# A change to a kernel

A Trainium2 kernel in raw Bass. Each change is traced through the code before it is run; then its result is given, and at the end why.

## The inputs

From the reference program:

~~~python
kernel_name = 'mk_cond_resid_d1_seqx_r4_3d6235'
_drawn_inputs = setup_inputs
def setup_inputs(seed: int=0):
    np.random.seed(seed)
    _w = jnp.asarray
    def _rec_inputs():
        import jax
        import jax.numpy as jnp
        _rk = jax.random.key(seed)
        x = -0.000125 + 0.9999 * jax.random.normal(jax.random.fold_in(_rk, 1), (64, 64, 1024), jnp.float32)
        _lenS = 64 - jax.random.randint(jax.random.fold_in(_rk, 7), (64,), 0, max(1, 64 // 4) + 1, jnp.int32)
        _lenS2 = 64 - jax.random.randint(jax.random.fold_in(_rk, 8), (64,), 0, max(1, 64 // 4) + 1, jnp.int32)
        itok_B_3_7 = jax.random.randint(jax.random.fold_in(_rk, 11), (64,), 3, 8, jnp.int32)
        return (x, itok_B_3_7)
    x, itok_B_3_7 = _rec_inputs()
    def _L0_cond_setup():
        import jax, jax.numpy as jnp
        import numpy as np
        RANK = 16
        ALPHA = 16.0
        SCALING = ALPHA / RANK
        N_ADAPTERS = 8
        IN_F = 1024
        OUT_F = 1024
        BATCH = 4
        SEQ = 512
        key = jax.random.key(seed)
        kx, ka, kb, ki = jax.random.split(key, 4)
        x = jax.random.normal(kx, (BATCH, SEQ, IN_F), dtype=jnp.float32)
        A = jax.random.normal(ka, (N_ADAPTERS, OUT_F, RANK), dtype=jnp.float32) * 0.02
        B = jax.random.normal(kb, (N_ADAPTERS, RANK, IN_F), dtype=jnp.float32) * 0.02
        adapter_ids = jax.random.randint(ki, (BATCH,), 0, N_ADAPTERS, dtype=jnp.int32)
        return {'x': x, 'A': A, 'B': B, 'adapter_ids': adapter_ids}
    _L0_cond_all = _L0_cond_setup()
    _L0_cond_in = {k: v for k, v in _L0_cond_all.items() if k in ('A', 'B')}
    del _L0_cond_all
    return {'x': x, 'itok_B_3_7': itok_B_3_7, 'L0_cond_A': _L0_cond_in['A'], 'L0_cond_B': _L0_cond_in['B']}
def setup_inputs(seed=0):
    import zlib
    import numpy as np
    out = dict(_drawn_inputs(seed))
    spreads = {}
    factors = {}
    for name, (base, spread) in spreads.items():
        noise = np.random.default_rng([zlib.crc32(name.encode()), seed]).standard_normal(out[name].shape)
        drawn = base * np.exp(spread * noise) if base else spread * noise
        out[name] = jnp.asarray(drawn.astype(out[name].dtype))
    for name, factor in factors.items():
        out[name] = (out[name] * factor).astype(out[name].dtype)
    return out
~~~

## The kernel

This version passes the check below.

~~~python
from contextlib import ExitStack
import numpy as np
import concourse.bass as bass
from concourse import mybir
def lora_kernel(nc: bass.Bass, x: bass.AP, ids: bass.AP, a_in: bass.AP, b_in: bass.AP, out: bass.AP):
    F32, F32R, I32 = mybir.dt.float32, mybir.dt.float32r, mybir.dt.int32
    ALU = mybir.AluOpType
    SEQS, SEQ, D = x.shape
    ADAPTERS, RANK, _ = b_in.shape
    P = 128
    CHUNKS = D // P
    PER_TILE = P // SEQ
    DUO_SEQS = 2 * PER_TILE
    DUOS = SEQS // DUO_SEQS
    TILES = 2 * DUOS
    BANK = 512
    HALF = CHUNKS // 2
    HALVES = D // BANK
    J = BANK // P
    QUAD = 2 * RANK
    K_UP = 4 * RANK
    UNITS = 4
    B_UNITS = 2
    A_BANKS = 4
    A_BY_ACT = (1, 3, 5, 7)
    A_BY_DVE = (0, 2, 4, 6)
    B_HOME, A_HOME, PARTS_HOME = TILES - 1, TILES - 2, TILES - 6
    B_OWN = CHUNKS * RANK
    rows = x.rearrange("s t d -> (s t) d").rearrange("(n p) d -> p n d", p=P)
    out_rows = out.rearrange("s t d -> (s t) d").rearrange("(n p) d -> p n d", p=P)
    LOADS = [(0, 1), (1, 2)] + [(t, t + 2) for t in range(2, TILES, 2)]
    LOAD_OF = {tile: n for n, (first, end) in enumerate(LOADS) for tile in range(first, end)}
    ctx = ExitStack()
    with ctx:
        def sb(name, shape, dt=F32):
            return ctx.enter_context(nc.sbuf_tensor(name, shape, dt))
        def pb(name, shape):
            return ctx.enter_context(nc.psum_tensor(name, shape, F32))
        def sem(name):
            return ctx.enter_context(nc.semaphore(name))
        x_all = sb("x_all", [P, TILES, D])
        id_row = sb("id_row", [1, SEQS], I32)
        b_table = sb("b_table", [P, ADAPTERS * B_OWN])
        a_table = sb("a_table", [P, ADAPTERS * BANK], F32R)
        ident = sb("ident", [P, P])
        x_t = [sb(f"x_t{i}", [P, CHUNKS, 2, P]) for i in range(2)]
        b_duo = [sb(f"b_duo{i}", [P, DUO_SEQS, CHUNKS, QUAD]) for i in range(2)]
        bx_parts = [sb(f"bx_parts{i}", [P, DUO_SEQS, P], F32R) for i in range(2)]
        a_duo = [sb(f"a_duo{i}", [P, DUO_SEQS, BANK], F32R) for i in range(2)]
        b_nat = x_all[:, B_HOME, :]
        a_nat = x_all[:, A_HOME, :].rearrange("p (a h j r) -> p a h j r", a=ADAPTERS, h=HALVES, j=J)
        a_parts = (x_all[:, PARTS_HOME:A_HOME, :].rearrange("p n d -> p (n d)")
                   .rearrange("p (a j h e t r) -> p a j h e t r", a=ADAPTERS, j=J, h=HALVES, e=2, t=2))
        t_bank = [pb(f"t_bank{i}", [P, BANK]) for i in range(2)]
        bx_bank = [pb(f"bx_bank{i}", [P, BANK]) for i in range(2)]
        y_banks = [pb(f"y_banks{i}", [P, D]) for i in range(2)]
        ids_loaded = sem("ids_loaded")
        a_loaded = sem("a_loaded")
        b_loaded = sem("b_loaded")
        x_loaded = [sem(f"x_loaded{n}") for n in range(len(LOADS))]
        stored = sem("stored")
        ident_steps = sem("ident_steps")
        parts_zeroed = sem("parts_zeroed")
        a_high_act = sem("a_high_act")
        a_high_dve = sem("a_high_dve")
        a_rest_dve = sem("a_rest_dve")
        a_rest_act = sem("a_rest_act")
        t_filled = sem("t_filled")
        t_copied = sem("t_copied")
        a_filled = sem("a_filled")
        a_copied_act = sem("a_copied_act")
        a_copied_dve = sem("a_copied_dve")
        a_gathered = sem("a_gathered")
        b_gathered = sem("b_gathered")
        bx_done = sem("bx_done")
        high_done = sem("high_done")
        rest_done = sem("rest_done")
        parts_done = sem("parts_done")
        y_filled = sem("y_filled")
        y_drained = sem("y_drained")
        block = ctx.enter_context(nc.Block())
        def a_bank(a):
            half = a % A_BANKS // 2
            return y_banks[a % 2][:, half * BANK:(half + 1) * BANK]
        def a_part(h, copy, part):
            return a_parts[:, :, :, h, copy, part, :]
        def a_rounded(h, copy, part):
            return a_part(h, copy, part).bitcast(F32R)
        def a_row(a):
            return a_table[:, a * BANK:(a + 1) * BANK]
        def own_tokens(duo, first_row, end_row):
            blocks = (bx_parts[duo % 2][first_row:end_row, :, :]
                      .rearrange("k (t s) (b n) -> k t (s b) n", t=2, b=PER_TILE))
            return blocks[:, :, 0::PER_TILE + 1, :]
        @block.sync
        def _(sp):
            sp.dma_start(a_nat.rearrange("p a h j r -> p a (h j r)"),
                         a_in.rearrange("a (p h j) r -> p a (h j r)", h=HALVES, j=J)).then_inc(a_loaded, 16)
            for n, (first, end) in enumerate(LOADS):
                if end > PARTS_HOME:
                    sp.wait_ge(a_filled, ADAPTERS)
                sp.dma_start(x_all[:, first:end, :], rows[:, first:end, :]).then_inc(x_loaded[n], 16)
            for tile in range(TILES):
                sp.wait_ge(y_drained, tile + 1)
                sp.dma_start(out_rows[:, tile, :], x_all[:, tile, :]).then_inc(stored, 16)
            sp.wait_ge(stored, 16 * TILES)
        @block.gpsimd
        def _(pool):
            nc.gpsimd.memset(ident[:, :], 0.0).then_inc(ident_steps, 1)
            pool.wait_ge(ident_steps, 1)
            nc.gpsimd.affine_select(out=ident[:, :], in_=ident[:, :], compare_op=ALU.not_equal, fill=1.0,
                                    base=0, pattern=[[-1, P]], channel_multiplier=1).then_inc(ident_steps, 1)
            for i in range(2):
                nc.gpsimd.memset(bx_parts[i][:, :, :].bitcast(F32), 0.0).then_inc(parts_zeroed, 1)
            pool.wait_ge(ids_loaded, 16)
            def adapters_of(duo):
                return nc.values_load_multi_w_load_instructions(
                    id_row[0:1, duo * DUO_SEQS:(duo + 1) * DUO_SEQS], engines=[pool.engine],
                    min_val=0, max_val=ADAPTERS - 1,
                    skip_runtime_bounds_check_because="the ids are indices of the adapters")[1]
            def gather_b(duo, adapters):
                if duo >= 2:
                    pool.wait_ge(bx_done, duo - 1)
                    pool.wait_ge(parts_done, duo - 1)
                for k in range(DUO_SEQS):
                    last = nc.gpsimd.tensor_copy(b_duo[duo % 2][:, k, :, :].rearrange("p c (e r) -> p c e r", e=2),
                                                 b_table[:, bass.ds(adapters[k] * B_OWN, B_OWN)]
                                                 .rearrange("p (c r) -> p c r", c=CHUNKS).unsqueeze(2)
                                                 .to_broadcast([P, CHUNKS, 2, RANK]))
                last.then_inc(b_gathered, 1)
            def gather_a(duo, adapters):
                if duo >= 2:
                    pool.wait_ge(y_filled, 2 * (duo - 1))
                    pool.wait_ge(parts_done, duo)
                for k in range(DUO_SEQS):
                    last = nc.gpsimd.tensor_copy(a_duo[duo % 2][:, k, :],
                                                 a_table[:, bass.ds(adapters[k] * BANK, BANK)])
                last.then_inc(a_gathered, 1)
            def double_parts(duo):
                pool.wait_ge(rest_done, duo + 1)
                pool.wait_ge(a_gathered, duo + 1)
                nc.gpsimd.tensor_copy(own_tokens(duo, K_UP, 2 * K_UP),
                                      own_tokens(duo, 0, K_UP)).then_inc(parts_done, 1)
            pool.wait_ge(t_copied, B_UNITS)
            here = adapters_of(0)
            gather_b(0, here)
            for duo in range(DUOS):
                if duo + 1 < DUOS:
                    after = adapters_of(duo + 1)
                    gather_b(duo + 1, after)
                if duo == 0:
                    pool.wait_ge(a_copied_act, len(A_BY_ACT))
                    pool.wait_ge(a_copied_dve, len(A_BY_DVE))
                gather_a(duo, here)
                double_parts(duo)
                here = after
        @block.tensor
        def _(pe):
            pe.wait_ge(ident_steps, 2)
            pe.wait_ge(b_loaded, 16)
            for unit in range(B_UNITS):
                for c in range(HALF):
                    last = nc.tensor.transpose(t_bank[unit][:, c * P:(c + 1) * P],
                                               b_nat[:, (unit * HALF + c) * P:(unit * HALF + c + 1) * P], ident[:, :])
                last.then_inc(t_filled, 1)
            def a_unit(a):
                if a == 0:
                    pe.wait_ge(a_high_act, HALVES)
                    pe.wait_ge(a_rest_act, 1)
                    pe.wait_ge(a_rest_dve, HALVES + 1)
                before = a - A_BANKS
                if before in A_BY_ACT:
                    pe.wait_ge(a_copied_act, A_BY_ACT.index(before) + 1)
                if before in A_BY_DVE:
                    pe.wait_ge(a_copied_dve, A_BY_DVE.index(before) + 1)
                filled = a_bank(a).rearrange("k (p j) -> k p j", j=J)
                for j in range(J):
                    part_rows = a_parts[:, a, j, :, :, :, :].rearrange("p h e t r -> p (h e t r)")
                    last = nc.tensor.transpose(filled[:, :, j], part_rows, ident[:, :])
                last.then_inc(a_filled, 1)
            def transpose_unit(duo, unit):
                tile, half = unit // 2, unit % 2
                pe.wait_ge(x_loaded[LOAD_OF[2 * duo + tile]], 16)
                pe.wait_ge(t_copied, B_UNITS + UNITS * duo + unit - 1)
                for c in range(HALF):
                    at = (half * HALF + c) * P
                    last = nc.tensor.transpose(t_bank[unit % 2][:, c * P:(c + 1) * P],
                                               x_all[:, 2 * duo + tile, at:at + P], ident[:, :])
                last.then_inc(t_filled, 1)
            def down(duo, first, end):
                if first == 0:
                    pe.wait_ge(b_gathered, duo + 1)
                    if duo >= 2:
                        pe.wait_ge(rest_done, duo - 1)
                pe.wait_ge(t_copied, B_UNITS + UNITS * duo + (3 if end <= HALF else 4))
                for c in range(first, end):
                    for k in range(DUO_SEQS):
                        tile, s = k // PER_TILE, k % PER_TILE
                        last = nc.tensor.matmul(bx_bank[duo % 2][k * QUAD:(k + 1) * QUAD, 0:SEQ],
                                                b_duo[duo % 2][:, k, c, :],
                                                x_t[duo % 2][:, c, tile, s * SEQ:(s + 1) * SEQ],
                                                start=(c == 0), stop=(c == CHUNKS - 1))
                if end == CHUNKS:
                    last.then_inc(bx_done, 1)
            def up(duo):
                pe.wait_ge(a_gathered, duo + 1)
                pe.wait_ge(parts_done, duo + 1)
                for tile in range(2):
                    if duo == 0:
                        pe.wait_ge(a_copied_act, len(A_BY_ACT))
                        pe.wait_ge(a_copied_dve, len(A_BY_DVE))
                    else:
                        pe.wait_ge(y_drained, 2 * (duo - 1) + tile + 1)
                    for s in range(PER_TILE):
                        for h in range(HALVES):
                            ranks = slice(h * K_UP, (h + 1) * K_UP)
                            k = tile * PER_TILE + s
                            last = nc.tensor.matmul(y_banks[tile][:, h * BANK:(h + 1) * BANK],
                                                    bx_parts[duo % 2][ranks, k, :], a_duo[duo % 2][ranks, k, :],
                                                    start=(s == 0), stop=(s == PER_TILE - 1))
                    last.then_inc(y_filled, 1)
            transpose_unit(0, 0)
            transpose_unit(0, 1)
            for a in range(A_BANKS):
                a_unit(a)
            transpose_unit(0, 2)
            transpose_unit(0, 3)
            for a in range(A_BANKS, ADAPTERS):
                a_unit(a)
            for duo in range(DUOS):
                if duo + 1 < DUOS:
                    transpose_unit(duo + 1, 0)
                    transpose_unit(duo + 1, 1)
                down(duo, 0, HALF)
                if duo + 1 < DUOS:
                    transpose_unit(duo + 1, 2)
                    transpose_unit(duo + 1, 3)
                down(duo, HALF, CHUNKS)
                if duo:
                    up(duo - 1)
            up(DUOS - 1)
        @block.scalar
        def _(act):
            act.dma_start(b_nat, b_in.rearrange("a r i -> (a r) i")).then_inc(b_loaded, 16)
            act.dma_start(id_row[:, :], ids.rearrange("(o s) -> o s", o=1)).then_inc(ids_loaded, 16)
            act.wait_ge(a_loaded, 16)
            for h in range(HALVES):
                nc.scalar.copy(a_rounded(h, 1, 0), a_nat[:, :, h, :, :]).then_inc(a_high_act, 1)
            act.wait_ge(a_rest_dve, 1)
            nc.scalar.copy(a_rounded(0, 1, 1), a_part(0, 0, 1)).then_inc(a_rest_act, 1)
            for unit in range(B_UNITS):
                act.wait_ge(t_filled, unit + 1)
                nc.scalar.copy(
                    b_table[:, :].rearrange("p (a c r) -> p c a r", a=ADAPTERS, c=CHUNKS)
                    [:, unit * HALF:(unit + 1) * HALF],
                    t_bank[unit][:, :].rearrange("p (c a r) -> p c a r", c=HALF, a=ADAPTERS)).then_inc(t_copied, 1)
            def copy_x(duo, unit):
                tile, half = unit // 2, unit % 2
                act.wait_ge(t_filled, B_UNITS + UNITS * duo + unit + 1)
                nc.scalar.copy(x_t[duo % 2][:, half * HALF:(half + 1) * HALF, tile, :],
                               t_bank[unit % 2][:, :].rearrange("p (c n) -> p c n", c=HALF)).then_inc(t_copied, 1)
            def copy_a(a):
                act.wait_ge(a_filled, a + 1)
                nc.scalar.copy(a_row(a), a_bank(a)).then_inc(a_copied_act, 1)
            def split_high(duo):
                act.wait_ge(bx_done, duo + 1)
                if duo < 2:
                    act.wait_ge(parts_zeroed, duo + 1)
                else:
                    act.wait_ge(y_filled, 2 * (duo - 1))
                for k in range(DUO_SEQS):
                    s = k % PER_TILE
                    last = nc.scalar.copy(bx_parts[duo % 2][0:QUAD, k, s * SEQ:(s + 1) * SEQ],
                                          bx_bank[duo % 2][k * QUAD:(k + 1) * QUAD, 0:SEQ])
                last.then_inc(high_done, 1)
            copy_x(0, 0)
            copy_x(0, 1)
            copy_a(A_BY_ACT[0])
            copy_a(A_BY_ACT[1])
            copy_x(0, 2)
            copy_x(0, 3)
            copy_a(A_BY_ACT[2])
            copy_a(A_BY_ACT[3])
            for duo in range(DUOS):
                if duo + 1 < DUOS:
                    for unit in range(UNITS):
                        copy_x(duo + 1, unit)
                split_high(duo)
        @block.vector
        def _(dve):
            dve.wait_ge(a_loaded, 16)
            for h in range(HALVES):
                nc.vector.tensor_copy(a_rounded(h, 0, 0), a_nat[:, :, h, :, :]).then_inc(a_high_dve, 1)
            for h in range(HALVES):
                dve.wait_ge(a_high_dve, h + 1)
                nc.vector.tensor_tensor(a_rounded(h, 0, 1), a_nat[:, :, h, :, :], a_part(h, 0, 0),
                                        ALU.subtract).then_inc(a_rest_dve, 1)
            dve.wait_ge(a_rest_dve, HALVES)
            nc.vector.tensor_copy(a_rounded(1, 1, 1), a_part(1, 0, 1)).then_inc(a_rest_dve, 1)
            for a in A_BY_DVE:
                dve.wait_ge(a_filled, a + 1)
                nc.vector.tensor_copy(a_row(a), a_bank(a)).then_inc(a_copied_dve, 1)
            def split_rest(duo):
                dve.wait_ge(high_done, duo + 1)
                for k in range(DUO_SEQS):
                    s = k % PER_TILE
                    cols = slice(s * SEQ, (s + 1) * SEQ)
                    last = nc.vector.tensor_tensor(bx_parts[duo % 2][QUAD:K_UP, k, cols],
                                                   bx_bank[duo % 2][k * QUAD:(k + 1) * QUAD, 0:SEQ],
                                                   bx_parts[duo % 2][0:QUAD, k, cols], ALU.subtract)
                last.then_inc(rest_done, 1)
            def add_x(duo, tile):
                dve.wait_ge(y_filled, 2 * duo + tile + 1)
                here = x_all[:, 2 * duo + tile, :].rearrange("n (p h j) -> n p h j", h=HALVES, j=J)
                product = y_banks[tile][:, :].rearrange("n (h p j) -> n p h j", h=HALVES, j=J)
                nc.vector.tensor_tensor(here, product, here, ALU.add).then_inc(y_drained, 1)
            split_rest(0)
            for duo in range(1, DUOS):
                add_x(duo - 1, 0)
                split_rest(duo)
                add_x(duo - 1, 1)
            add_x(DUOS - 1, 0)
            add_x(DUOS - 1, 1)
def kernel(x, itok_B_3_7, L0_cond_A, L0_cond_B):
    import concourse.bacc as bacc
    from concourse.bass_utils import run_bass_kernel_spmd
    nc = bacc.Bacc("TRN2", target_bir_lowering=False, num_devices=1)
    arrays, args = {}, []
    for name, a in (("x", x), ("ids", itok_B_3_7), ("A", L0_cond_A), ("B", L0_cond_B)):
        a = np.ascontiguousarray(a)
        arrays[f"in_{name}"] = a
        args.append(nc.dram_tensor(f"in_{name}", a.shape, mybir.dt.from_np(a.dtype), kind="ExternalInput").ap())
    out = nc.dram_tensor("out_y", x.shape, mybir.dt.float32, kind="ExternalOutput").ap()
    lora_kernel(nc, *args, out)
    return run_bass_kernel_spmd(nc, [arrays], core_ids=[0]).results[0]["out_y"]
~~~

## The check

Each version is built for the chip and then run in the instruction-level simulator with its race detector on. The run must end, and the outputs must be finite and agree with the reference within bounds. A version can fail by a data race, a semaphore race, a deadlock, NaN or inf, wrong values, a read of memory that it has not written, or a refusal by the build. The simulator fills memory that was never written with NaN and refuses most reads of bytes that still belong to an earlier tile.

## Change 1, to the kernel above

~~~diff
--- before.py
+++ after.py
@@ -24,8 +24,11 @@
     A_BANKS = 4
     A_BY_ACT = (1, 3, 5, 7)
     A_BY_DVE = (0, 2, 4, 6)
+    OWN_BY_POOL, OWN_BY_DVE = (0, 1, 2), 3
     B_HOME, A_HOME, PARTS_HOME = TILES - 1, TILES - 2, TILES - 6
     B_OWN = CHUNKS * RANK
+    WARM_UPS = 24
+    T_BANKS = 3
     rows = x.rearrange("s t d -> (s t) d").rearrange("(n p) d -> p n d", p=P)
     out_rows = out.rearrange("s t d -> (s t) d").rearrange("(n p) d -> p n d", p=P)
     LOADS = [(0, 1), (1, 2)] + [(t, t + 2) for t in range(2, TILES, 2)]
@@ -51,8 +54,8 @@
         a_nat = x_all[:, A_HOME, :].rearrange("p (a h j r) -> p a h j r", a=ADAPTERS, h=HALVES, j=J)
         a_parts = (x_all[:, PARTS_HOME:A_HOME, :].rearrange("p n d -> p (n d)")
                    .rearrange("p (a j h e t r) -> p a j h e t r", a=ADAPTERS, j=J, h=HALVES, e=2, t=2))
-        t_bank = [pb(f"t_bank{i}", [P, BANK]) for i in range(2)]
-        bx_bank = [pb(f"bx_bank{i}", [P, BANK]) for i in range(2)]
+        t_bank = [pb(f"t_bank{i}", [P, BANK]) for i in range(T_BANKS)]
+        bx_bank = pb("bx_bank", [P, 2, SEQ])
         y_banks = [pb(f"y_banks{i}", [P, D]) for i in range(2)]
         ids_loaded = sem("ids_loaded")
         a_loaded = sem("a_loaded")
@@ -70,7 +73,8 @@
         a_filled = sem("a_filled")
         a_copied_act = sem("a_copied_act")
         a_copied_dve = sem("a_copied_dve")
-        a_gathered = sem("a_gathered")
+        a_gathered_pool = sem("a_gathered_pool")
+        a_gathered_dve = sem("a_gathered_dve")
         b_gathered = sem("b_gathered")
         bx_done = sem("bx_done")
         high_done = sem("high_done")
@@ -88,6 +92,12 @@
             return a_part(h, copy, part).bitcast(F32R)
         def a_row(a):
             return a_table[:, a * BANK:(a + 1) * BANK]
+        def own_bx(duo, k):
+            return bx_bank[k * QUAD:(k + 1) * QUAD, duo % 2, :]
+        def adapters_of(engine, first, end):
+            return nc.values_load_multi_w_load_instructions(
+                id_row[0:1, first:end], engines=[engine.engine], min_val=0, max_val=ADAPTERS - 1,
+                skip_runtime_bounds_check_because="the ids are indices of the adapters")[1]
         def own_tokens(duo, first_row, end_row):
             blocks = (bx_parts[duo % 2][first_row:end_row, :, :]
                       .rearrange("k (t s) (b n) -> k t (s b) n", t=2, b=PER_TILE))
@@ -113,50 +123,50 @@
             for i in range(2):
                 nc.gpsimd.memset(bx_parts[i][:, :, :].bitcast(F32), 0.0).then_inc(parts_zeroed, 1)
             pool.wait_ge(ids_loaded, 16)
-            def adapters_of(duo):
-                return nc.values_load_multi_w_load_instructions(
-                    id_row[0:1, duo * DUO_SEQS:(duo + 1) * DUO_SEQS], engines=[pool.engine],
-                    min_val=0, max_val=ADAPTERS - 1,
-                    skip_runtime_bounds_check_because="the ids are indices of the adapters")[1]
-            def gather_b(duo, adapters):
+            def gather_b(duo):
+                adapters = adapters_of(pool, duo * DUO_SEQS, (duo + 1) * DUO_SEQS)
                 if duo >= 2:
                     pool.wait_ge(bx_done, duo - 1)
-                    pool.wait_ge(parts_done, duo - 1)
                 for k in range(DUO_SEQS):
                     last = nc.gpsimd.tensor_copy(b_duo[duo % 2][:, k, :, :].rearrange("p c (e r) -> p c e r", e=2),
                                                  b_table[:, bass.ds(adapters[k] * B_OWN, B_OWN)]
                                                  .rearrange("p (c r) -> p c r", c=CHUNKS).unsqueeze(2)
                                                  .to_broadcast([P, CHUNKS, 2, RANK]))
                 last.then_inc(b_gathered, 1)
+                return adapters
             def gather_a(duo, adapters):
+                if duo >= 1:
+                    pool.wait_ge(parts_done, duo)
                 if duo >= 2:
                     pool.wait_ge(y_filled, 2 * (duo - 1))
-                    pool.wait_ge(parts_done, duo)
-                for k in range(DUO_SEQS):
+                for k in OWN_BY_POOL:
                     last = nc.gpsimd.tensor_copy(a_duo[duo % 2][:, k, :],
                                                  a_table[:, bass.ds(adapters[k] * BANK, BANK)])
-                last.then_inc(a_gathered, 1)
+                last.then_inc(a_gathered_pool, 1)
             def double_parts(duo):
+                pool.wait_ge(a_gathered_pool, duo + 1)
+                pool.wait_ge(b_gathered, min(duo + 3, DUOS))
                 pool.wait_ge(rest_done, duo + 1)
-                pool.wait_ge(a_gathered, duo + 1)
                 nc.gpsimd.tensor_copy(own_tokens(duo, K_UP, 2 * K_UP),
                                       own_tokens(duo, 0, K_UP)).then_inc(parts_done, 1)
             pool.wait_ge(t_copied, B_UNITS)
-            here = adapters_of(0)
-            gather_b(0, here)
+            here = gather_b(0)
+            after = gather_b(1)
+            pool.wait_ge(a_copied_act, len(A_BY_ACT))
+            pool.wait_ge(a_copied_dve, len(A_BY_DVE))
+            gather_a(0, here)
             for duo in range(DUOS):
+                here = after
+                if duo + 2 < DUOS:
+                    after = gather_b(duo + 2)
+                double_parts(duo)
                 if duo + 1 < DUOS:
-                    after = adapters_of(duo + 1)
-                    gather_b(duo + 1, after)
-                if duo == 0:
-                    pool.wait_ge(a_copied_act, len(A_BY_ACT))
-                    pool.wait_ge(a_copied_dve, len(A_BY_DVE))
-                gather_a(duo, here)
-                double_parts(duo)
-                here = after
+                    gather_a(duo + 1, here)
         @block.tensor
         def _(pe):
             pe.wait_ge(ident_steps, 2)
+            for _ in range(WARM_UPS):
+                nc.tensor.transpose(t_bank[0][:, 0:P], ident[:, :], ident[:, :])
             pe.wait_ge(b_loaded, 16)
             for unit in range(B_UNITS):
                 for c in range(HALF):
@@ -180,30 +190,30 @@
                 last.then_inc(a_filled, 1)
             def transpose_unit(duo, unit):
                 tile, half = unit // 2, unit % 2
+                filled = B_UNITS + UNITS * duo + unit
                 pe.wait_ge(x_loaded[LOAD_OF[2 * duo + tile]], 16)
-                pe.wait_ge(t_copied, B_UNITS + UNITS * duo + unit - 1)
+                if filled >= T_BANKS:
+                    pe.wait_ge(t_copied, filled - T_BANKS + 1)
                 for c in range(HALF):
                     at = (half * HALF + c) * P
-                    last = nc.tensor.transpose(t_bank[unit % 2][:, c * P:(c + 1) * P],
+                    last = nc.tensor.transpose(t_bank[filled % T_BANKS][:, c * P:(c + 1) * P],
                                                x_all[:, 2 * duo + tile, at:at + P], ident[:, :])
                 last.then_inc(t_filled, 1)
-            def down(duo, first, end):
-                if first == 0:
-                    pe.wait_ge(b_gathered, duo + 1)
-                    if duo >= 2:
-                        pe.wait_ge(rest_done, duo - 1)
-                pe.wait_ge(t_copied, B_UNITS + UNITS * duo + (3 if end <= HALF else 4))
-                for c in range(first, end):
+            def down(duo):
+                pe.wait_ge(b_gathered, duo + 1)
+                if duo >= 2:
+                    pe.wait_ge(rest_done, duo - 1)
+                pe.wait_ge(t_copied, B_UNITS + UNITS * (duo + 1))
+                for c in range(CHUNKS):
                     for k in range(DUO_SEQS):
                         tile, s = k // PER_TILE, k % PER_TILE
-                        last = nc.tensor.matmul(bx_bank[duo % 2][k * QUAD:(k + 1) * QUAD, 0:SEQ],
-                                                b_duo[duo % 2][:, k, c, :],
+                        last = nc.tensor.matmul(own_bx(duo, k), b_duo[duo % 2][:, k, c, :],
                                                 x_t[duo % 2][:, c, tile, s * SEQ:(s + 1) * SEQ],
                                                 start=(c == 0), stop=(c == CHUNKS - 1))
-                if end == CHUNKS:
-                    last.then_inc(bx_done, 1)
+                last.then_inc(bx_done, 1)
             def up(duo):
-                pe.wait_ge(a_gathered, duo + 1)
+                pe.wait_ge(a_gathered_pool, duo + 1)
+                pe.wait_ge(a_gathered_dve, duo + 1)
                 pe.wait_ge(parts_done, duo + 1)
                 for tile in range(2):
                     if duo == 0:
@@ -229,13 +239,9 @@
                 a_unit(a)
             for duo in range(DUOS):
                 if duo + 1 < DUOS:
-                    transpose_unit(duo + 1, 0)
-                    transpose_unit(duo + 1, 1)
-                down(duo, 0, HALF)
-                if duo + 1 < DUOS:
-                    transpose_unit(duo + 1, 2)
-                    transpose_unit(duo + 1, 3)
-                down(duo, HALF, CHUNKS)
+                    for unit in range(UNITS):
+                        transpose_unit(duo + 1, unit)
+                down(duo)
                 if duo:
                     up(duo - 1)
             up(DUOS - 1)
@@ -243,22 +249,23 @@
         def _(act):
             act.dma_start(b_nat, b_in.rearrange("a r i -> (a r) i")).then_inc(b_loaded, 16)
             act.dma_start(id_row[:, :], ids.rearrange("(o s) -> o s", o=1)).then_inc(ids_loaded, 16)
-            act.wait_ge(a_loaded, 16)
-            for h in range(HALVES):
-                nc.scalar.copy(a_rounded(h, 1, 0), a_nat[:, :, h, :, :]).then_inc(a_high_act, 1)
-            act.wait_ge(a_rest_dve, 1)
-            nc.scalar.copy(a_rounded(0, 1, 1), a_part(0, 0, 1)).then_inc(a_rest_act, 1)
             for unit in range(B_UNITS):
                 act.wait_ge(t_filled, unit + 1)
                 nc.scalar.copy(
                     b_table[:, :].rearrange("p (a c r) -> p c a r", a=ADAPTERS, c=CHUNKS)
                     [:, unit * HALF:(unit + 1) * HALF],
                     t_bank[unit][:, :].rearrange("p (c a r) -> p c a r", c=HALF, a=ADAPTERS)).then_inc(t_copied, 1)
+            act.wait_ge(a_loaded, 16)
+            for h in range(HALVES):
+                nc.scalar.copy(a_rounded(h, 1, 0), a_nat[:, :, h, :, :]).then_inc(a_high_act, 1)
+            act.wait_ge(a_rest_dve, 1)
+            nc.scalar.copy(a_rounded(0, 1, 1), a_part(0, 0, 1)).then_inc(a_rest_act, 1)
             def copy_x(duo, unit):
                 tile, half = unit // 2, unit % 2
                 act.wait_ge(t_filled, B_UNITS + UNITS * duo + unit + 1)
                 nc.scalar.copy(x_t[duo % 2][:, half * HALF:(half + 1) * HALF, tile, :],
-                               t_bank[unit % 2][:, :].rearrange("p (c n) -> p c n", c=HALF)).then_inc(t_copied, 1)
+                               t_bank[(B_UNITS + UNITS * duo + unit) % T_BANKS][:, :]
+                               .rearrange("p (c n) -> p c n", c=HALF)).then_inc(t_copied, 1)
             def copy_a(a):
                 act.wait_ge(a_filled, a + 1)
                 nc.scalar.copy(a_row(a), a_bank(a)).then_inc(a_copied_act, 1)
@@ -271,7 +278,7 @@
                 for k in range(DUO_SEQS):
                     s = k % PER_TILE
                     last = nc.scalar.copy(bx_parts[duo % 2][0:QUAD, k, s * SEQ:(s + 1) * SEQ],
-                                          bx_bank[duo % 2][k * QUAD:(k + 1) * QUAD, 0:SEQ])
+                                          own_bx(duo, k))
                 last.then_inc(high_done, 1)
             copy_x(0, 0)
             copy_x(0, 1)
@@ -306,7 +313,7 @@
                     s = k % PER_TILE
                     cols = slice(s * SEQ, (s + 1) * SEQ)
                     last = nc.vector.tensor_tensor(bx_parts[duo % 2][QUAD:K_UP, k, cols],
-                                                   bx_bank[duo % 2][k * QUAD:(k + 1) * QUAD, 0:SEQ],
+                                                   own_bx(duo, k),
                                                    bx_parts[duo % 2][0:QUAD, k, cols], ALU.subtract)
                 last.then_inc(rest_done, 1)
             def add_x(duo, tile):
@@ -314,11 +321,24 @@
                 here = x_all[:, 2 * duo + tile, :].rearrange("n (p h j) -> n p h j", h=HALVES, j=J)
                 product = y_banks[tile][:, :].rearrange("n (h p j) -> n p h j", h=HALVES, j=J)
                 nc.vector.tensor_tensor(here, product, here, ALU.add).then_inc(y_drained, 1)
-            split_rest(0)
-            for duo in range(1, DUOS):
-                add_x(duo - 1, 0)
+            def gather_a(duo):
+                k = duo * DUO_SEQS + OWN_BY_DVE
+                adapter = adapters_of(dve, k, k + 1)[0]
+                if duo >= 2:
+                    dve.wait_ge(y_filled, 2 * (duo - 1))
+                nc.vector.tensor_copy(a_duo[duo % 2][:, OWN_BY_DVE, :],
+                                      a_table[:, bass.ds(adapter * BANK, BANK)]).then_inc(a_gathered_dve, 1)
+            dve.wait_ge(ids_loaded, 16)
+            dve.wait_ge(a_copied_act, len(A_BY_ACT))
+            dve.wait_ge(a_copied_dve, len(A_BY_DVE))
+            gather_a(0)
+            for duo in range(DUOS):
                 split_rest(duo)
-                add_x(duo - 1, 1)
+                for tile in range(2):
+                    if duo:
+                        add_x(duo - 1, tile)
+                if duo + 1 < DUOS:
+                    gather_a(duo + 1)
             add_x(DUOS - 1, 0)
             add_x(DUOS - 1, 1)
 def kernel(x, itok_B_3_7, L0_cond_A, L0_cond_B):
~~~

### Trace

1. Hunks in order. Sizes: P=128, SEQ=64, DUO_SEQS=4, DUOS=16, QUAD=32, HALF=4, B_UNITS=2, UNITS=4.
- New constants: `OWN_BY_POOL`, `OWN_BY_DVE`, `WARM_UPS`, `T_BANKS = 3`.
- `t_bank` grows to three banks. The two `bx_bank` tensors become one `[P, 2, SEQ]` tensor.
- `a_gathered` splits into `a_gathered_pool` and `a_gathered_dve`.
- `own_bx` slices `bx_bank` by `duo % 2`. `adapters_of` takes an engine.
- Pool: `gather_b` loses its `parts_done` wait and runs two duos ahead. `gather_a` copies k=0..2. `double_parts` waits on `b_gathered`.
- PE: 24 warm-up transposes into `t_bank[0]`, a ring of three banks, `down` in one piece, `up` waiting on both gather semaphores.
- ACT: the B copies move ahead of the A copies, `copy_x` uses the ring, `split_high` reads `own_bx`.
- DVE: `split_rest` reads `own_bx`, a new `gather_a` handles k=3, and the loop is reordered.

2. PSUM space. `t_bank` takes 3 × 2048 B, `bx_bank` 2 × 64 × 4 = 512 B, and `y_banks` 2 × 4096 B. That is 14848 B, or 8 banks if `bx_bank` gets a whole bank, against 16384 B. The alignment that the allocator gives `y_banks[0]` after a 512 B tensor is not in the printed lines, and the verdict does not rest on it. `bx_bank` starts after three whole banks, so both of its halves lie in one bank.

3. Do two engines meet in that bank? `own_bx(duo, k)` is partitions `k*32:(k+1)*32`, bytes 0..255 for an even duo and 256..511 for an odd duo. With k=0..3, each duo covers all four quadrants.
- Writer: `down(duo)` waits on `b_gathered >= duo+1`, on `rest_done >= duo-1` only `if duo >= 2`, and on `t_copied >= 2+4*(duo+1)`.
- Readers: `split_high(duo)` after `bx_done >= duo+1`, and `split_rest(duo)` after `high_done >= duo+1`.

4. ACT reads against `down(1)`. ACT's order is `copy_x(1,0..3)`, `split_high(0)`, `copy_x(2,0..3)`, `split_high(1)`. PE runs `transpose_unit(2,0..3)` before `down(1)`. Those have filled = 10..13 and wait on `t_copied` >= 8, 9, 10, 11. Count 11 comes from `copy_x(2,0)`, which ACT issues after `split_high(0)`. The Trainium skill, "PSUM — Partial Sum Buffer", calls the ScalarE queue strict FIFO, so `split_high(0)` is at least issued ahead of that increment. For `down(15)` no transposes precede it and its wait is `t_copied >= 66`, the last copy, which ACT issues before `split_high(14)`. There the ACT read of duo 14 has no order against PE's writes from that wait.

5. DVE reads against `down(1)`. `split_rest(0)` starts at `high_done >= 1` and reads bytes 0..255 of all four quadrants. `down(1)` writes bytes 256..511 of the same quadrants. Does any wait of `down(1)` imply `rest_done >= 1`?
- The `rest_done` wait is skipped for duo 1.
- `b_gathered >= 2` comes from `after = gather_b(1)`, before the Pool loop and before any `double_parts`.
- `t_copied >= 10`, and the 11 of step 4, come from ACT, which up to `copy_x(2,0)` waits on nothing from DVE's main loop.
- `up(0)` waits on `parts_done >= 1`, which implies `rest_done >= 1`, but PE issues `up(0)` after `down(1)`.

Nothing orders the two. The same PSUM page of the Trainium skill says that two engines on one bank × quadrant collide even at disjoint columns, and that the guard must go by bank, not by address. Before the change, `bx_bank[0]` and `bx_bank[1]` were separate banks, which is why a wait two duos back was enough.

6. Middle and last trips. `down(8)` waits on `rest_done >= 7`, which covers `split_rest(6)`, the same half. `split_rest(7)` reads the other half. `b_gathered >= 9` comes from `gather_b(8)` in Pool trip 6, after `double_parts(5)`, giving only `rest_done >= 6`. The earlier `up(6)` gives `rest_done >= 7`. `down(15)` waits for 14 and leaves `split_rest(14)` open. The gap is present on every trip from duo 1 to duo 15.

7. Written-bits. `start=(c == 0)` clears the bits of the whole bank in quadrant k, but not the data. The group of the previous duo is complete by then, and each k has its own quadrant, so the sums themselves stay right.

8. The ring. The B units fill banks 0 and 1 (filled 0, 1). filled=2 takes bank 2 with no wait, as its first use. filled=3 takes bank 0 and waits on `t_copied >= 1`, the B copy out of bank 0. filled=65 takes bank 2 and waits for 63, the copy of fill 62, which is also bank 2. `copy_x` uses the same index. `x_t[duo % 2]`: `copy_x(2,u)` overwrites what `down(0)` read, after `act.wait_ge(bx_done, 1)` in `split_high(0)`, which closes it.

9. Warm-ups read `ident` after `ident_steps >= 2` and write `t_bank[0][:, 0:P]`. The B transpose then overwrites those bytes on the same engine. The PSUM page of the Trainium skill states that matmuls start and complete in program order, and ACT reads only after `t_filled >= 1`.

10. Pool waits. The `parts_done` wait removed from `gather_b` concerned no byte of `b_duo`, whose overwrite is still guarded by `bx_done >= duo-1`. In `double_parts(0)`, `b_gathered >= 3` is met by `gather_b(2)` just before it. For duo 13, min(16,16)=16 is met by `gather_b(15)`, and duos 14 and 15 need no more. Register handoff: trip 0 sets `here` to the ids of duo 1 before `gather_a(1, here)`. Trip 14 has `here` = ids of 15 for `gather_a(15)`. The indices agree.

11. DVE `gather_a`. It reads `id_row` after `ids_loaded >= 16` and `a_table` after both `a_copied` waits reach 4. It writes `a_duo[duo % 2][:, 3, :]`, disjoint from Pool's k=0..2, after `y_filled >= 2*(duo-1)`, that is after `up(duo-2)`. Both operands are F32R in SBUF. Whether the builder accepts a register offset on a VectorE input the Trainium skill does not say.

12. Cycles? `up(d)` needs DVE `gather_a(d)` from trip d-1, which needs `up(d-2)`. It also needs `y_drained >= 2(d-1)+tile+1` from `add_x(d-1)` in DVE trip d, after `split_rest(d)`, which needs `down(d)`, issued before `up(d-1)`. Pool `gather_b(d+2)` needs `down(d)`, and `down(d+2)` comes later. The moved ACT block needs only `t_filled` 1 and 2, while `a_unit(0)` waits on A copies that precede `copy_x(0,0)`. `transpose_unit(0,3)` needs `t_copied >= 3`, given by `copy_x(0,0)`. No cycle appears.

13. Weighing. Counts, indices and waits hold elsewhere. The alignment of step 2 and the operand of step 11 are unsettled and could bring a refusal or other fault first. The fault shown by the printed lines is the missing order of steps 5 and 6, present on every schedule. The forecast is a PSUM bank conflict, first between the matmuls of `down(1)` and the reads of `split_rest(0)` in `bx_bank`.

Verdict before the run: it fails with a data race (chance of passing: 9 in 100).

### Result

The version failed with a data race.

~~~text
PsumBankConflict: PSUM bank conflict (core 0): PE WRITE(bx_bank) and the earlier DVE READ(bx_bank) both use PSUM bank 3, partitions 0-31, and nothing orders them: the earlier instruction is DVE instruction #11 and engine PE is only synchronized with DVE instructions through #7.
Prior Instruction I-2690 : DVE TensorTensor wait:S[high_done]>=1 out=[dt.float32r@bx_parts0_set+16384:[[512, 32], [1, 64]]] in=[dt.float32@bx_bank_set:[[128, 32], [1, 64]], dt.float32r@bx_parts0_set:[[512, 32], [1, 64]]] op=AluOpType.subtract 
Current Instruction I-1368 :  PE Matmult wait:S[t_copied]>=10 out=[dt.float32@bx_bank_set+64:[[128, 32], [1, 64]]] in=[dt.float32@x_t1_set:[[2048, 128], [1, 64]], dt.float32@b_duo1_set:[[1024, 128], [1, 32]]] start_tensor_calc=True stop_tensor_calc=False tile_size=(128, 32) tile_position=(0, 0) 
~~~

## Trying a fix

Steps 5 and 6 found this fault. The PE write at `bx_bank_set+64` in bank 3 is `down(1)`, k=0; DVE instruction #11 is `split_rest(0)`, k=0. A repair must make `down(duo)` wait for `rest_done >= duo`, since nine whole banks would not fit.

~~~diff
--- before.py
+++ after.py
@@ -202,6 +202,6 @@
             def down(duo):
                 pe.wait_ge(b_gathered, duo + 1)
-                if duo >= 2:
-                    pe.wait_ge(rest_done, duo - 1)
+                if duo:
+                    pe.wait_ge(rest_done, duo)
                 pe.wait_ge(t_copied, B_UNITS + UNITS * (duo + 1))
                 for c in range(CHUNKS):
~~~

`rest_done >= duo` puts `split_rest(duo - 1)` before `down(duo)`, and through `high_done` also `split_high(duo - 1)`. It equally keeps the DVE reads of one duo apart from the ACT reads of the next. That `split_rest` needs at most `down(duo - 1)`, `up(duo - 3)` and transposes already issued, so no cycle appears. The placement of `y_banks` after 512 B and later trips remain the risks, judged small. Chance of passing: 90 in 100.

The patched version passed the check.

The pass confirms that `pe.wait_ge(rest_done, duo)` closes the reported conflict and brings no deadlock with these inputs; the patched version was not run on a chip. The patch cures the fault on every trip, since `high_done` carries the ScalarE reads too. It gives up the overlap of `down(duo)` with the reads of the duo before, and keeps the shared bank and the third `t_bank`. The "must" of the try is too strong. With `T_BANKS = 2`, two banks for `bx_bank` and the four of `y_banks` make eight, so each parity could have its own bank again and the wait two duos back would do. That repair would give up the third `t_bank`.

## Why change 1 failed

The deciding rule comes from the Trainium skill, "PSUM — Partial Sum Buffer": two engines must be kept apart by bank × quadrant, not by address. On a chip an overlap raises `PSUM_COLLISION` and can give wrong reads (not run). Before the change, even and odd duos had a bank each, so the wait two duos back protected every read that `down` could meet.

The trace in hindsight. Step 5 decided it: it went through the waits of `down(1)`, found none that implies `rest_done >= 1`, and named the pair that the message reports.

The runs settle two doubts. The build accepted the PSUM layout of step 2 and the register offset on the VectorE input of step 11. Step 2 inferred the placement of `bx_bank` from allocation order, without the allocator's lines, and "bank 3" confirms it.

The gaps on later trips (step 6) and the ScalarE read against `down(15)` (step 4) follow from the code. No run reports them, and the patched version closes them with the same wait.

To carry over. When two PSUM buffers that had a bank each are packed into one bank, check that any two accesses by different engines to one bank and quadrant are ordered, directly or through other waits, whichever half each touches. Here each TensorE write must come after every earlier ScalarE and VectorE read of that bank and quadrant. A wait two trips back leaves open the reads of the trip before, which are in the other half.
